# A change to a kernel

A Trainium2 kernel in raw Bass. Each change is traced through the code before it is run; then its result is given, and at the end why.

## The kernel

This version passes the check below.

~~~python
from contextlib import ExitStack
import numpy as np
import concourse.bass as bass
from concourse import mybir
P = 128
F = 32
S = 512
HALF = F // 2
N_SMALL = 8
N_GATHER = F - N_SMALL
GROUP = 16
CHUNKS = GROUP * N_GATHER // P
N_GROUPS = S // GROUP
RING = 18
BATCH = 64
GPB = BATCH // GROUP
N_BATCH = S // BATCH
QUADS = BATCH // 4
BLOCK = 128
N_BLOCK = S // BLOCK
KT = 4
T_SLOTS = 3
SHIFT = [(r + HALF) % F for r in range(F)]
ALU = mybir.AluOpType
ACT = mybir.ActivationFunctionType
F32 = mybir.dt.float32
F16 = mybir.dt.float16
BF16 = mybir.dt.bfloat16
I32 = mybir.dt.int32
U16 = mybir.dt.uint16
U8 = mybir.dt.uint8
def small_features(rows):
    return sorted(sorted(range(F), key=lambda f: (rows[f], f))[:N_SMALL])
def build(nc, rows, table, gather_ids, gather_base, small_ids, row_ids, low_mask, dense_mask,
          dense, identity, w1, b1, w2, b2, w3, out):
    small = small_features(rows)
    first_row = [sum(rows[:f]) for f in range(F)]
    H1 = w1.shape[2]
    H2 = w2.shape[2]
    M1, M2 = H1 // P, H2 // P
    RPP = row_ids.shape[1]
    small_parts = [rows[f] // RPP for f in small]
    with ExitStack() as ctx:
        def sb(name, shape, dt=F32):
            return ctx.enter_context(nc.sbuf_tensor(name, shape, dt))
        def psum(name, shape):
            return ctx.enter_context(nc.psum_tensor(name, shape, F32))
        def sem(name):
            return ctx.enter_context(nc.semaphore(name))
        ident = sb("ident", [P, P])
        raw_ids = sb("raw_ids", [P, N_GROUPS * CHUNKS], I32)
        base_ids = sb("base_ids", [P, N_GROUPS * CHUNKS], I32)
        row_of = sb("row_of", [P, N_GROUPS * CHUNKS], I32)
        rows_in = sb("rows_in", [P, RING, CHUNKS, P])
        small_bc = sb("small_bc", [P, N_SMALL, S], I32)
        small_half = sb("small_half", [P, 2, S], F16)
        row_num = sb("row_num", [P, RPP])
        tab = sb("tab", [P, T_SLOTS, RPP, P])
        tab_top = tab[:].rearrange("p b r d -> p b (r d)").bitcast(BF16).rearrange(
            "p b (r d h) -> p b r d h", d=P, h=2)[:, :, :, :, 1]
        tab_byte = tab[:].rearrange("p b r d -> p b (r d)").bitcast(U8).rearrange(
            "p b (w y) -> p b w y", y=4)
        byte1 = sb("byte1", [P, 2, RPP * P], BF16)
        byte0 = sb("byte0", [P, 2, RPP * P], BF16)
        onehot = sb("onehot", [P, 2, RPP, S], BF16)
        et_padded = sb("et_padded", [P, HALF + S * F])
        et = et_padded[:, HALF:].rearrange("p (s f) -> p s f", f=F)
        et_top = et_padded[:, HALF:].bitcast(BF16).rearrange("p (s f h) -> p s f h", f=F, h=2)
        et_low = et_padded[:, HALF:].bitcast(U16).rearrange("p (s f h) -> p s f h", f=F, h=2)
        mask_low = sb("mask_low", [P, HALF], I32)
        mask_dense = sb("mask_dense", [P, KT], I32)
        dense_at = sb("dense_at", [P, KT, S])
        own = sb("own", [P, 2, QUADS, F])
        packed = sb("packed", [P, 2, QUADS, HALF])
        z = sb("z", [P, 2, KT, BLOCK])
        w1_sb = sb("w1_sb", [P, KT, H1])
        w2_sb = sb("w2_sb", [P, M1, H2])
        w3_sb = sb("w3_sb", [P, M2])
        b1_sb = sb("b1_sb", [P, M1])
        b2_sb = sb("b2_sb", [P, M2])
        h1 = sb("h1", [P, M1, BLOCK])
        h2 = sb("h2", [P, M2, BLOCK])
        y_sb = sb("y_sb", [1, S])
        turned = psum("turned", [P, 2, 512])
        dots = psum("dots", [P, QUADS, 4, F])
        h1_ps = psum("h1_ps", [P, M1, BLOCK])
        h2y_ps = psum("h2y_ps", [P, 4, BLOCK])
        picked = dots[:].rearrange("p (b h c) s f -> p b h (c s f)", b=2, h=2)
        ids_loaded = sem("ids_loaded")
        rows_known = sem("rows_known")
        small_loaded = [sem(f"small_loaded{i}") for i in range(2)]
        consts_loaded = sem("consts_loaded")
        weights_loaded = sem("weights_loaded")
        dense_zeroed = sem("dense_zeroed")
        dense_loaded = sem("dense_loaded")
        tab_loaded = [sem(f"tab_loaded{i}") for i in range(T_SLOTS)]
        gathered = [sem(f"gathered{i}") for i in range(RING)]
        small_halved = sem("small_halved")
        onehot_made = sem("onehot_made")
        small_picked = sem("small_picked")
        small_placed = sem("small_placed")
        transposed = sem("transposed")
        placed_dve = sem("placed_dve")
        placed_act = sem("placed_act")
        products_done = sem("products_done")
        bytes_dve = sem("bytes_dve")
        bytes_act = sem("bytes_act")
        own_copied = sem("own_copied")
        shifted = sem("shifted")
        packed_ready = sem("packed_ready")
        spread_act = sem("spread_act")
        spread_dve = sem("spread_dve")
        z_ready = sem("z_ready")
        l1_done = sem("l1_done")
        h1_ready = sem("h1_ready")
        l2_done = sem("l2_done")
        h2_ready = sem("h2_ready")
        l3_done = sem("l3_done")
        y_copied = sem("y_copied")
        out_stored = sem("out_stored")
        block = ctx.enter_context(nc.Block())
        @block.sync
        def _(sp):
            sp.dma_start(raw_ids[:], gather_ids).then_inc(ids_loaded, 16)
            sp.dma_start(base_ids[:], gather_base).then_inc(ids_loaded, 16)
            def load_table(i):
                r0 = first_row[small[i]]
                n = small_parts[i]
                sp.dma_start(tab[0:n, i % T_SLOTS],
                             table[r0:r0 + n * RPP, :].rearrange("(p r) d -> p r d", r=RPP)
                             ).then_inc(tab_loaded[i % T_SLOTS], 16)
            load_table(0)
            sp.dma_start(small_bc[:, 1:, :], small_ids[1:, :].partition_broadcast(P)
                         ).then_inc(small_loaded[1], 16)
            for i in range(1, T_SLOTS):
                load_table(i)
            sp.dma_start(ident[:], identity).then_inc(consts_loaded, 16)
            sp.dma_start(mask_low[:], low_mask).then_inc(consts_loaded, 16)
            sp.dma_start(mask_dense[:], dense_mask).then_inc(consts_loaded, 16)
            sp.wait_ge(dense_zeroed, 1)
            for a in range(HALF):
                row = 32 * (a // KT) + a
                sp.dma_start(dense_at[row:row + 1, a % KT, :], dense[a:a + 1, :]
                             ).then_inc(dense_loaded, 16)
            for i in range(T_SLOTS, N_SMALL):
                sp.wait_ge(small_picked, i - T_SLOTS + 1)
                load_table(i)
            for dst, src in ((w1_sb, w1), (w2_sb, w2), (w3_sb, w3), (b1_sb, b1), (b2_sb, b2)):
                sp.dma_start(dst[:], src).then_inc(weights_loaded, 16)
            sp.wait_ge(y_copied, N_BLOCK)
            sp.dma_start(out, y_sb[:]).then_inc(out_stored, 16)
            sp.wait_ge(out_stored, 16)
        @block.gpsimd
        def _(pool):
            pool.wait_ge(rows_known, 1)
            for g in range(N_GROUPS):
                if g >= RING:
                    pool.wait_ge(transposed, g - RING + 1)
                for c in range(CHUNKS):
                    n = g * CHUNKS + c
                    nc.gpsimd.indirect_dma_start(
                        out=rows_in[:, g % RING, c, :], out_offset=None, in_=table,
                        in_offset=bass.IndirectOffsetOnAxis(ap=row_of[:, n:n + 1], axis=0)
                    ).then_inc(gathered[g % RING], 16)
        def place_group(copy, g):
            return copy(et[:, g * GROUP:(g + 1) * GROUP, 0:N_GATHER],
                        turned[:, g % 2, 0:GROUP * N_GATHER].rearrange("p (s f) -> p s f", s=GROUP))
        def spread(copy, k, q, s):
            col = (k % 2) * BATCH + s * QUADS
            return copy(z[32 * q:32 * q + 32, (k // 2) % 2, :, col:col + QUADS],
                        packed[32 * s:32 * s + 32, k % 2, :, KT * q:KT * q + KT]
                        .rearrange("p c k -> p k c"))
        @block.tensor
        def _(pe):
            for i in range(N_SMALL):
                pe.wait_ge(tab_loaded[i % T_SLOTS], 16 * (i // T_SLOTS + 1))
                if i >= 2:
                    pe.wait_ge(small_placed, 2 * (i - 1))
                n = small_parts[i]
                for r in range(RPP):
                    pe.wait_ge(onehot_made, i * RPP + r + 1)
                    nc.tensor.matmul(picked[:, i % 2, 0, :], tab_top[0:n, i % T_SLOTS, r],
                                     onehot[0:n, i % 2, r, :],
                                     start=(r == 0), stop=(r == RPP - 1))
                pe.wait_ge(bytes_dve, i + 1)
                pe.wait_ge(bytes_act, i + 1)
                for r in range(RPP):
                    for byte in (byte1, byte0):
                        mm = nc.tensor.matmul(picked[:, i % 2, 1, :],
                                              byte[0:n, i % 2, r * P:(r + 1) * P],
                                              onehot[0:n, i % 2, r, :],
                                              start=(r == 0 and byte is byte1),
                                              stop=(r == RPP - 1 and byte is byte0))
                mm.then_inc(small_picked, 1)
            def transpose_batch(k):
                for g in range(k * GPB, (k + 1) * GPB):
                    if g == 0:
                        pe.wait_ge(consts_loaded, 48)
                    pe.wait_ge(gathered[g % RING], 16 * CHUNKS * (g // RING + 1))
                    if g >= 2:
                        pe.wait_ge((placed_dve, placed_act)[g % 2], g // 2)
                    for c in range(CHUNKS):
                        mm = nc.tensor.transpose(turned[:, g % 2, c * P:(c + 1) * P],
                                                 rows_in[:, g % RING, c, :], ident[:])
                    mm.then_inc(transposed, 1)
            def products(k):
                if k == 0:
                    pe.wait_ge(small_placed, 2 * N_SMALL)
                else:
                    pe.wait_ge(own_copied, 4 * k)
                for g in range(k * GPB, (k + 1) * GPB):
                    pe.wait_ge((placed_dve, placed_act)[g % 2], g // 2 + 1)
                    for c in range((g % GPB) * 4, (g % GPB) * 4 + 4):
                        s0 = k * BATCH + 4 * c
                        four = et_padded[:, HALF + s0 * F:HALF + (s0 + 4) * F]
                        mm = nc.tensor.matmul(dots[:, c], four, four, start=True, stop=True)
                mm.then_inc(products_done, 1)
            def layer1(b):
                if b == 0:
                    pe.wait_ge(weights_loaded, 16 * 5)
                pe.wait_ge(z_ready, 2 * (b + 1))
                if b >= 1:
                    pe.wait_ge(h1_ready, M1 * b)
                for m in range(M1):
                    for t in range(KT):
                        mm = nc.tensor.matmul(h1_ps[:, m, :], w1_sb[:, t, m * P:(m + 1) * P],
                                              z[:, b % 2, t, :], start=(t == 0), stop=(t == KT - 1))
                mm.then_inc(l1_done, 1)
            def layers23(b):
                pe.wait_ge(h1_ready, M1 * (b + 1))
                if b >= 1:
                    pe.wait_ge(y_copied, b)
                for m in range(M2):
                    for t in range(M1):
                        mm = nc.tensor.matmul(h2y_ps[:, m, :], w2_sb[:, t, m * P:(m + 1) * P],
                                              h1[:, t, :], start=(t == 0), stop=(t == M1 - 1))
                mm.then_inc(l2_done, 1)
                pe.wait_ge(h2_ready, M2 * (b + 1))
                for t in range(M2):
                    mm = nc.tensor.matmul(h2y_ps[0:1, M2, :], w3_sb[:, t:t + 1], h2[:, t, :],
                                          start=(t == 0), stop=(t == M2 - 1))
                mm.then_inc(l3_done, 1)
            for k in range(N_BATCH):
                transpose_batch(k)
                if k >= 2:
                    if k % 2 == 0:
                        layer1(k // 2 - 1)
                    else:
                        layers23(k // 2 - 1)
                products(k)
            layer1(N_BLOCK - 1)
            layers23(N_BLOCK - 1)
        @block.scalar
        def _(act):
            act.dma_start(small_bc[:, 0:1, :], small_ids[0:1, :].partition_broadcast(P)
                          ).then_inc(small_loaded[0], 16)
            act.dma_start(row_num[:], row_ids).then_inc(small_loaded[0], 16)
            def place_small(i):
                act.wait_ge(small_picked, i + 1)
                nc.scalar.copy(et_top[:, :, N_GATHER + i, 1], picked[:, i % 2, 0, :]
                               ).then_inc(small_placed, 1)
                nc.scalar.copy(et_low[:, :, N_GATHER + i, 0], picked[:, i % 2, 1, :]
                               ).then_inc(small_placed, 1)
            for i in range(N_SMALL):
                if i == 0:
                    act.wait_ge(small_loaded[0], 32)
                if i == 1:
                    act.wait_ge(small_loaded[1], 16)
                if i >= 2:
                    act.wait_ge(onehot_made, RPP * (i - 1))
                nc.scalar.copy(small_half[:, i % 2, :], small_bc[:, i, :]).then_inc(small_halved, 1)
                act.wait_ge(tab_loaded[i % T_SLOTS], 16 * (i // T_SLOTS + 1))
                if i >= 2:
                    act.wait_ge(small_picked, i - 1)
                nc.scalar.mul(byte1[0:small_parts[i], i % 2, :], tab_byte[0:small_parts[i], i % T_SLOTS, :, 1], 256.0
                              ).then_inc(bytes_act, 1)
                if i >= 1:
                    place_small(i - 1)
            place_small(N_SMALL - 1)
            def relu1(b):
                act.wait_ge(l1_done, b + 1)
                if b >= 1:
                    act.wait_ge(l2_done, b)
                if b == 0:
                    act.wait_ge(weights_loaded, 16 * 5)
                for m in range(M1):
                    nc.scalar.activation(h1[:, m, :], h1_ps[:, m, :], ACT.Relu,
                                         bias=b1_sb[:, m:m + 1]).then_inc(h1_ready, 1)
            for k in range(N_BATCH):
                for g in range(k * GPB + 1, (k + 1) * GPB, 2):
                    act.wait_ge(transposed, g + 1)
                    place_group(nc.scalar.copy, g).then_inc(placed_act, 1)
                if k >= 2 and k % 2 == 0:
                    relu1(k // 2 - 1)
                act.wait_ge(products_done, k + 1)
                if k >= 2:
                    act.wait_ge(packed_ready, k - 1)
                for s in range(4):
                    nc.scalar.copy(own[32 * s:32 * s + 32, k % 2], dots[32 * s:32 * s + 32, :, s, :]
                                   ).then_inc(own_copied, 1)
                act.wait_ge(packed_ready, k + 1)
                if k % 2 == 0 and k // 2 >= 2:
                    act.wait_ge(l1_done, k // 2 - 1)
                for s in (0, 1):
                    for q in range(4):
                        spread(nc.scalar.copy, k, q, s).then_inc(spread_act, 1)
            relu1(N_BLOCK - 1)
        @block.vector
        def _(dve):
            nc.vector.memset(dense_at[:], 0.0).then_inc(dense_zeroed, 1)
            dve.wait_ge(ids_loaded, 32)
            nc.vector.tensor_tensor(row_of[:], raw_ids[:], base_ids[:], ALU.add
                                    ).then_inc(rows_known, 1)
            for i in range(N_SMALL):
                dve.wait_ge(small_halved, i + 1)
                if i >= 2:
                    dve.wait_ge(small_picked, i - 1)
                for r in range(RPP):
                    nc.vector.tensor_scalar(onehot[:, i % 2, r, :], small_half[:, i % 2, :],
                                            row_num[:, r:r + 1], None, ALU.is_equal
                                            ).then_inc(onehot_made, 1)
                dve.wait_ge(tab_loaded[i % T_SLOTS], 16 * (i // T_SLOTS + 1))
                nc.vector.tensor_copy(byte0[0:small_parts[i], i % 2, :], tab_byte[0:small_parts[i], i % T_SLOTS, :, 0]
                                      ).then_inc(bytes_dve, 1)
            def relu2(b):
                dve.wait_ge(l2_done, b + 1)
                if b >= 1:
                    dve.wait_ge(l3_done, b)
                if b == 0:
                    dve.wait_ge(weights_loaded, 16 * 5)
                for m in range(M2):
                    nc.vector.tensor_scalar(h2[:, m, :], h2y_ps[:, m, :], b2_sb[:, m:m + 1], 0.0,
                                            ALU.add, ALU.max).then_inc(h2_ready, 1)
                dve.wait_ge(l3_done, b + 1)
                nc.vector.tensor_copy(y_sb[0:1, b * BLOCK:(b + 1) * BLOCK], h2y_ps[0:1, M2, :]
                                      ).then_inc(y_copied, 1)
            for k in range(N_BATCH):
                for g in range(k * GPB, (k + 1) * GPB, 2):
                    dve.wait_ge(transposed, g + 1)
                    place_group(nc.vector.tensor_copy, g).then_inc(placed_dve, 1)
                if k >= 3 and k % 2 == 1:
                    relu2(k // 2 - 1)
                if k == 0:
                    dve.wait_ge(consts_loaded, 48)
                    dve.wait_ge(dense_loaded, 16 * HALF)
                dve.wait_ge(own_copied, 4 * (k + 1))
                if k >= 2:
                    dve.wait_ge(spread_act, 8 * (k - 1))
                    dve.wait_ge(spread_dve, 8 * (k - 1))
                nc.vector.stream_shuffle(packed[:, k % 2], own[:, k % 2, :, HALF:F], SHIFT
                                         ).then_inc(shifted, 1)
                dve.wait_ge(shifted, k + 1)
                nc.vector.copy_predicated(packed[:, k % 2],
                                          mask_low[:].unsqueeze(1).broadcast_to([P, QUADS, HALF]),
                                          own[:, k % 2, :, 0:HALF]).then_inc(packed_ready, 1)
                dve.wait_ge(packed_ready, k + 1)
                if k % 2 == 0 and k // 2 >= 2:
                    dve.wait_ge(l1_done, k // 2 - 1)
                for s in (2, 3):
                    for q in range(4):
                        spread(nc.vector.tensor_copy, k, q, s).then_inc(spread_dve, 1)
                dve.wait_ge(spread_act, 8 * (k + 1))
                dve.wait_ge(spread_dve, 8 * (k + 1))
                half = slice((k % 2) * BATCH, (k % 2 + 1) * BATCH)
                nc.vector.copy_predicated(
                    z[:, (k // 2) % 2, :, half],
                    mask_dense[:].unsqueeze(2).broadcast_to([P, KT, BATCH]),
                    dense_at[:, :, k * BATCH:(k + 1) * BATCH]).then_inc(z_ready, 1)
            relu2(N_BLOCK - 1)
def layout_constants(rows):
    gather_feats = [f for f in range(F) if f not in small_features(rows)]
    order = gather_feats + small_features(rows)
    first_row = np.concatenate([[0], np.cumsum(rows)[:-1]]).astype(np.int32)
    base = np.tile(first_row[gather_feats], S).reshape(N_GROUPS * CHUNKS, P).T
    pair = {}
    n = 0
    for i in range(F):
        for j in range(i + 1, F):
            pair[i, j] = n
            n += 1
    w1_rows = np.zeros((P, KT), np.int64)
    low_mask = np.zeros((P, HALF), np.int32)
    dense_mask = np.zeros((P, KT), np.int32)
    for a in range(HALF):
        q, k = a // KT, a % KT
        for r in range(F):
            if r == a:
                w1_rows[32 * q + r, k] = n + a
                dense_mask[32 * q + r, k] = 1
                continue
            lo, hi = (HALF + a, HALF + r) if r < a else (a, r)
            f, g = sorted((order[lo], order[hi]))
            w1_rows[32 * q + r, k] = pair[f, g]
            if r > a:
                low_mask[r::32, a] = 1
    return gather_feats, base, w1_rows, low_mask, dense_mask
def kernel(**inputs):
    import concourse.bacc as _bacc
    from concourse.bass_utils import run_bass_kernel_spmd as _run
    x = {k: np.asarray(v) for k, v in inputs.items()}
    tables = [x[f"tbl_{f}"] for f in range(F)]
    rows = [t.shape[0] for t in tables]
    small = small_features(rows)
    rpp = -(-max(rows[f] for f in small) // P)
    gather_feats, base, w1_rows, low_mask, dense_mask = layout_constants(rows)
    ids = x["ids"]
    def sample_order(a):
        return a.reshape(*a.shape[:-1], N_BATCH, QUADS, 4).swapaxes(-1, -2).reshape(a.shape)
    def tiles(w):
        return w.reshape(w.shape[0] // P, P, -1).transpose(1, 0, 2)
    arrays = {
        "table": np.concatenate(tables, axis=0),
        "gather_ids": ids[:, gather_feats].reshape(N_GROUPS * CHUNKS, P).T,
        "gather_base": base,
        "small_ids": ids[:, small].T,
        "row_ids": (np.arange(P)[:, None] * rpp + np.arange(rpp)).astype(np.float32),
        "low_mask": low_mask,
        "dense_mask": dense_mask,
        "dense": sample_order(x["dense_ctx"].T),
        "identity": np.eye(P, dtype=np.float32),
        "w1": x["W_top1"][w1_rows],
        "b1": x["b_top1"].reshape(-1, P).T,
        "w2": tiles(x["W_top2"]),
        "b2": x["b_top2"].reshape(-1, P).T,
        "w3": x["W_top3"].reshape(-1, P).T,
    }
    nc = _bacc.Bacc("TRN2", target_bir_lowering=False, num_devices=1)
    args = []
    for name, a in arrays.items():
        a = arrays[name] = np.ascontiguousarray(a)
        args.append(nc.dram_tensor(name, a.shape, mybir.dt.from_np(a.dtype), kind="ExternalInput").ap())
    out = nc.dram_tensor("out", (1, S), F32, kind="ExternalOutput").ap()
    build(nc, rows, *args, out)
    y = _run(nc, [arrays], core_ids=[0]).results[0]["out"]
    return y.reshape(N_BATCH, 4, QUADS).swapaxes(1, 2).reshape(S, 1)
~~~

## The check

Each version is built for the chip and then run in the instruction-level simulator with its race detector on. The run must end, and the outputs must be finite and agree with the reference within bounds. A version can fail by a data race, a semaphore race, a deadlock, NaN or inf, wrong values, a read of memory that it has not written, or a refusal by the build. The simulator fills memory that was never written with NaN and refuses most reads of bytes that still belong to an earlier tile.

## Change 1, to the kernel above

~~~diff
--- before.py
+++ after.py
@@ -105,7 +105,8 @@
         products_done = sem("products_done")
         bytes_dve = sem("bytes_dve")
         bytes_act = sem("bytes_act")
-        own_copied = sem("own_copied")
+        own_act = sem("own_act")
+        own_dve = sem("own_dve")
         shifted = sem("shifted")
         packed_ready = sem("packed_ready")
         spread_act = sem("spread_act")
@@ -165,6 +166,8 @@
         def place_group(copy, g):
             return copy(et[:, g * GROUP:(g + 1) * GROUP, 0:N_GATHER],
                         turned[:, g % 2, 0:GROUP * N_GATHER].rearrange("p (s f) -> p s f", s=GROUP))
+        def own_block(copy, k, s):
+            return copy(own[32 * s:32 * s + 32, k % 2], dots[32 * s:32 * s + 32, :, s, :])
         def spread(copy, k, q, s):
             col = (k % 2) * BATCH + s * QUADS
             return copy(z[32 * q:32 * q + 32, (k // 2) % 2, :, col:col + QUADS],
@@ -207,7 +210,8 @@
                 if k == 0:
                     pe.wait_ge(small_placed, 2 * N_SMALL)
                 else:
-                    pe.wait_ge(own_copied, 4 * k)
+                    pe.wait_ge(own_act, 2 * k)
+                    pe.wait_ge(own_dve, 2 * k)
                 for g in range(k * GPB, (k + 1) * GPB):
                     pe.wait_ge((placed_dve, placed_act)[g % 2], g // 2 + 1)
                     for c in range((g % GPB) * 4, (g % GPB) * 4 + 4):
@@ -215,18 +219,20 @@
                         four = et_padded[:, HALF + s0 * F:HALF + (s0 + 4) * F]
                         mm = nc.tensor.matmul(dots[:, c], four, four, start=True, stop=True)
                 mm.then_inc(products_done, 1)
-            def layer1(b):
-                if b == 0:
-                    pe.wait_ge(weights_loaded, 16 * 5)
-                pe.wait_ge(z_ready, 2 * (b + 1))
-                if b >= 1:
-                    pe.wait_ge(h1_ready, M1 * b)
-                for m in range(M1):
+            def layer1(b, half):
+                if half == 0:
+                    if b == 0:
+                        pe.wait_ge(weights_loaded, 16 * 5)
+                    pe.wait_ge(z_ready, 2 * (b + 1))
+                    if b >= 1:
+                        pe.wait_ge(h1_ready, M1 * b)
+                for m in range(half * M1 // 2, (half + 1) * M1 // 2):
                     for t in range(KT):
                         mm = nc.tensor.matmul(h1_ps[:, m, :], w1_sb[:, t, m * P:(m + 1) * P],
                                               z[:, b % 2, t, :], start=(t == 0), stop=(t == KT - 1))
-                mm.then_inc(l1_done, 1)
-            def layers23(b):
+                if half == 1:
+                    mm.then_inc(l1_done, 1)
+            def layer2(b):
                 pe.wait_ge(h1_ready, M1 * (b + 1))
                 if b >= 1:
                     pe.wait_ge(y_copied, b)
@@ -235,21 +241,32 @@
                         mm = nc.tensor.matmul(h2y_ps[:, m, :], w2_sb[:, t, m * P:(m + 1) * P],
                                               h1[:, t, :], start=(t == 0), stop=(t == M1 - 1))
                 mm.then_inc(l2_done, 1)
+            def layer3(b):
                 pe.wait_ge(h2_ready, M2 * (b + 1))
                 for t in range(M2):
                     mm = nc.tensor.matmul(h2y_ps[0:1, M2, :], w3_sb[:, t:t + 1], h2[:, t, :],
                                           start=(t == 0), stop=(t == M2 - 1))
                 mm.then_inc(l3_done, 1)
+            transpose_batch(0)
             for k in range(N_BATCH):
-                transpose_batch(k)
-                if k >= 2:
+                products(k)
+                b = k // 2 - 1
+                if b >= 0:
                     if k % 2 == 0:
-                        layer1(k // 2 - 1)
+                        layer1(b, 0)
                     else:
-                        layers23(k // 2 - 1)
-                products(k)
-            layer1(N_BLOCK - 1)
-            layers23(N_BLOCK - 1)
+                        layer2(b)
+                if k + 1 < N_BATCH:
+                    transpose_batch(k + 1)
+                if b >= 0:
+                    if k % 2 == 0:
+                        layer1(b, 1)
+                    else:
+                        layer3(b)
+            layer1(N_BLOCK - 1, 0)
+            layer1(N_BLOCK - 1, 1)
+            layer2(N_BLOCK - 1)
+            layer3(N_BLOCK - 1)
         @block.scalar
         def _(act):
             act.dma_start(small_bc[:, 0:1, :], small_ids[0:1, :].partition_broadcast(P)
@@ -277,33 +294,42 @@
                 if i >= 1:
                     place_small(i - 1)
             place_small(N_SMALL - 1)
+            def place(k):
+                for g in range(k * GPB + 1, (k + 1) * GPB, 2):
+                    act.wait_ge(transposed, g + 1)
+                    place_group(nc.scalar.copy, g).then_inc(placed_act, 1)
             def relu1(b):
+                if b == 0:
+                    act.wait_ge(weights_loaded, 16 * 5)
                 act.wait_ge(l1_done, b + 1)
                 if b >= 1:
                     act.wait_ge(l2_done, b)
-                if b == 0:
-                    act.wait_ge(weights_loaded, 16 * 5)
                 for m in range(M1):
                     nc.scalar.activation(h1[:, m, :], h1_ps[:, m, :], ACT.Relu,
                                          bias=b1_sb[:, m:m + 1]).then_inc(h1_ready, 1)
-            for k in range(N_BATCH):
-                for g in range(k * GPB + 1, (k + 1) * GPB, 2):
-                    act.wait_ge(transposed, g + 1)
-                    place_group(nc.scalar.copy, g).then_inc(placed_act, 1)
-                if k >= 2 and k % 2 == 0:
-                    relu1(k // 2 - 1)
+            def take_own(k):
                 act.wait_ge(products_done, k + 1)
                 if k >= 2:
                     act.wait_ge(packed_ready, k - 1)
-                for s in range(4):
-                    nc.scalar.copy(own[32 * s:32 * s + 32, k % 2], dots[32 * s:32 * s + 32, :, s, :]
-                                   ).then_inc(own_copied, 1)
+                for s in (0, 1):
+                    own_block(nc.scalar.copy, k, s).then_inc(own_act, 1)
+            def spread_half(k):
                 act.wait_ge(packed_ready, k + 1)
                 if k % 2 == 0 and k // 2 >= 2:
                     act.wait_ge(l1_done, k // 2 - 1)
                 for s in (0, 1):
                     for q in range(4):
                         spread(nc.scalar.copy, k, q, s).then_inc(spread_act, 1)
+            place(0)
+            for k in range(N_BATCH):
+                take_own(k)
+                if k + 2 < N_BATCH:
+                    place(k + 1)
+                spread_half(k)
+                if k + 2 == N_BATCH:
+                    place(k + 1)
+                if k >= 2 and k % 2 == 0:
+                    relu1(k // 2 - 1)
             relu1(N_BLOCK - 1)
         @block.vector
         def _(dve):
@@ -322,28 +348,28 @@
                 dve.wait_ge(tab_loaded[i % T_SLOTS], 16 * (i // T_SLOTS + 1))
                 nc.vector.tensor_copy(byte0[0:small_parts[i], i % 2, :], tab_byte[0:small_parts[i], i % T_SLOTS, :, 0]
                                       ).then_inc(bytes_dve, 1)
+            def place(k):
+                for g in range(k * GPB, (k + 1) * GPB, 2):
+                    dve.wait_ge(transposed, g + 1)
+                    place_group(nc.vector.tensor_copy, g).then_inc(placed_dve, 1)
             def relu2(b):
                 dve.wait_ge(l2_done, b + 1)
                 if b >= 1:
                     dve.wait_ge(l3_done, b)
-                if b == 0:
-                    dve.wait_ge(weights_loaded, 16 * 5)
                 for m in range(M2):
                     nc.vector.tensor_scalar(h2[:, m, :], h2y_ps[:, m, :], b2_sb[:, m:m + 1], 0.0,
                                             ALU.add, ALU.max).then_inc(h2_ready, 1)
+            def keep_y(b):
                 dve.wait_ge(l3_done, b + 1)
                 nc.vector.tensor_copy(y_sb[0:1, b * BLOCK:(b + 1) * BLOCK], h2y_ps[0:1, M2, :]
                                       ).then_inc(y_copied, 1)
-            for k in range(N_BATCH):
-                for g in range(k * GPB, (k + 1) * GPB, 2):
-                    dve.wait_ge(transposed, g + 1)
-                    place_group(nc.vector.tensor_copy, g).then_inc(placed_dve, 1)
-                if k >= 3 and k % 2 == 1:
-                    relu2(k // 2 - 1)
-                if k == 0:
-                    dve.wait_ge(consts_loaded, 48)
-                    dve.wait_ge(dense_loaded, 16 * HALF)
-                dve.wait_ge(own_copied, 4 * (k + 1))
+            def take_own(k):
+                dve.wait_ge(products_done, k + 1)
+                for s in (2, 3):
+                    own_block(nc.vector.tensor_copy, k, s).then_inc(own_dve, 1)
+            def pack(k):
+                dve.wait_ge(own_act, 2 * (k + 1))
+                dve.wait_ge(own_dve, 2 * (k + 1))
                 if k >= 2:
                     dve.wait_ge(spread_act, 8 * (k - 1))
                     dve.wait_ge(spread_dve, 8 * (k - 1))
@@ -353,6 +379,7 @@
                 nc.vector.copy_predicated(packed[:, k % 2],
                                           mask_low[:].unsqueeze(1).broadcast_to([P, QUADS, HALF]),
                                           own[:, k % 2, :, 0:HALF]).then_inc(packed_ready, 1)
+            def spread_half(k):
                 dve.wait_ge(packed_ready, k + 1)
                 if k % 2 == 0 and k // 2 >= 2:
                     dve.wait_ge(l1_done, k // 2 - 1)
@@ -366,7 +393,25 @@
                     z[:, (k // 2) % 2, :, half],
                     mask_dense[:].unsqueeze(2).broadcast_to([P, KT, BATCH]),
                     dense_at[:, :, k * BATCH:(k + 1) * BATCH]).then_inc(z_ready, 1)
+            place(0)
+            dve.wait_ge(consts_loaded, 48)
+            dve.wait_ge(dense_loaded, 16 * HALF)
+            dve.wait_ge(weights_loaded, 16 * 5)
+            for k in range(N_BATCH):
+                b = k // 2 - 1
+                take_own(k)
+                if b >= 0 and k % 2 == 1:
+                    relu2(b)
+                pack(k)
+                if k + 2 < N_BATCH:
+                    place(k + 1)
+                spread_half(k)
+                if k + 2 == N_BATCH:
+                    place(k + 1)
+                if b >= 0 and k % 2 == 1:
+                    keep_y(b)
             relu2(N_BLOCK - 1)
+            keep_y(N_BLOCK - 1)
 def layout_constants(rows):
     gather_feats = [f for f in range(F) if f not in small_features(rows)]
     order = gather_feats + small_features(rows)
~~~

### Trace

**Step 1. The hunks.**
- H1: `own_copied` becomes `own_act` and `own_dve`.
- H2: `own_block` copies `dots` quadrant s (PSUM) to `own`.
- H3: `products` waits on `own_act` and `own_dve` at 2k.
- H4: `layer1` splits into halves over `h1_ps`; `layers23` splits into `layer2` and `layer3`.
- H5: PE order becomes T0, then per k: P(k), L1a or L2, T(k+1), L1b or L3.
- H6: ACT order is place(0), then own(k), place(k+1), spread(k), relu1. At k=6 place comes after spread. ACT copies s=0,1 only.
- H7: DVE gains `take_own` (s=2,3), `keep_y` and `pack`; the waits on constants and weights are hoisted before the loop.

Constants: N_BATCH=8, GPB=4, N_BLOCK=4, CHUNKS=3, N_GROUPS=32. M1 and M2 come from the reference shapes, which are left out.

**Step 2. Do the own counts match?** Each engine adds 2 per batch. `products(k)` waits for 2k on both, so all reads of `dots` for batch k-1 have finished before it is overwritten. `pack(k)` waits for 2(k+1) on both. The last values are 16 and 16. Each semaphore has a single incrementing engine.

**Step 3. Do ACT and DVE collide in `dots`?** `dots` is [128,16,4,32] fp32, which is 8192 bytes or 4 banks. Both engines start on `products_done >= k+1` and read columns in all four banks. ACT reads partitions 0–63 (s=0,1) and DVE reads 64–127 (s=2,3). The Trainium skill, "PSUM — Partial Sum Buffer", states that two engines collide on the same bank and quadrant, and that different quadrants of one bank ran clean when measured. The quadrant sets {0,1} and {2,3} are disjoint. The DVE copy has one PSUM input and an SBUF fp32 output on the same partitions, which is a legal operand pair.

**Step 4. Is the DVE write of `own[64:128, k%2]` ordered after the readers of batch k-2?** DVE `take_own` has no `packed_ready` wait. The readers are the shuffle and `copy_predicated` of `pack(k-2)`. `spread_half(k-2)` runs `dve.wait_ge(packed_ready, k + 1)`, which has value k-1 and precedes `take_own(k)` in the DVE stream. The shuffle is covered by `dve.wait_ge(shifted, ...)`. ACT keeps `act.wait_ge(packed_ready, k - 1)`.

**Step 5. `turned` and `et`.** T(k+1) for group g waits for `placed_*` >= g//2, that is the placement of g-2. Group 4 waits for `placed_dve` 2 and group 5 for `placed_act` 2, both from place(0). Group 6 waits for `placed_dve` 3, which is group 4 inside DVE place(1). `products(k)` waits for g//2+1 per group. DVE reads `turned` bank 0 and ACT reads bank 1. place(k+1) writes `et` rows of batch k+1 only, and P(k) reads rows of batch k.

**Step 6. Progress, k=0 and 1.** T0 and place(0) complete, and P0 runs after `small_placed` 16. T1 needs group 4 placed by DVE. DVE runs own(0), then pack(0), which needs `own_act` 2, given by ACT right after P0. DVE then reaches place(1). ACT's place(1) needs `transposed` 6 and 8. PE issues group 6 after DVE places 4, and group 7 after ACT places 5. ACT spread(0) then runs, DVE's wait for `spread_act` 8 passes, and `z_ready` becomes 1. k=1 repeats this and gives `z_ready` 2. The hoisted `weights_loaded` wait needs SP to pass `small_picked` 5, which the earlier small phase supplies.

**Step 7. Progress, k=2 and 3.** PE runs P2, then L1a(0), which needs `z_ready` 2 from DVE spread(1). That spread needs only T2, already issued, and ACT spread(1). T3 follows with the placements, then L1b gives `l1_done` 1. ACT runs relu1(0) after spread(2), and neither spread(2) waits on `l1_done`, since k//2 is 1. P3 needs the placements of 12–15 and the own counts of 6. L2(0) needs `h1_ready` M1 from relu1(0), which precedes ACT own(3). DVE runs own(3), relu2(0) on `l2_done` 1, then pack(3) on `own_act` 8, then place(4). T4 completes. L3(0) needs `h2_ready` M2, already given. keep_y(0) follows spread(3), so no cycle forms.

**Step 8. Progress, k=4 to 7.** spread(4) waits for `l1_done` 1, set at k=2. spread(6) waits for 2, set at k=4. These guard the slot of `z` against its last reader. L2(1) at k=5 waits for `y_copied` 1 from k=3.

At k=6, PE runs P6 and L1a(2), which needs `z_ready` 6 from spread(5). Groups 28 and 29 go out, and group 30 waits for `placed_dve` 15. DVE runs spread(6) first, needing `spread_act` 56. ACT's spread(6) needs only `packed_ready` 7 and `l1_done` 2, and it also precedes ACT's place(7). Both engines then place, T7 ends, L1b gives `l1_done` 3, and relu1(2) runs.

At k=7 neither place condition holds (9<8 and 9==8 are false). In the tail, L1(3) waits for `z_ready` 8 and `h1_ready` 3·M1. L2(3) waits for `y_copied` 3, then relu2(3), L3(3) and keep_y(3) give 4, the value SP waits for.

**Step 9. Does the split break accumulation in `h1_ps`?** The cut falls between values of m, so every group from t=0 to t=3 is issued whole. `half * M1 // 2` parses as (half·M1)//2 and covers 0..M1-1. The transposes in between write `turned`, a separate tensor. A later `start=True` clears bits only and leaves finished data in place. The second half carries no waits, but the first half's waits precede it in the PE stream. `l1_done` sits on the last matmul. The Trainium skill, "TensorE: Matmul & The Clock Gate", states that matmuls complete in program order, so this increment covers both halves. relu1 reads only after it.

**Step 10. `h2y_ps`, one bank of 2048 bytes.** L2(b) writes after `y_copied` b. keep_y(b-1) follows `l3_done` b, which follows `h2_ready`, so all earlier reads are done. relu2(b) reads after `l2_done` b+1. L3(b) writes after `h2_ready` M2(b+1), which counts every relu2 read. keep_y reads after `l3_done` b+1. The rewrite of `h2` waits for `l3_done` b and the rewrite of `h1` for `l2_done` b.

**Step 11. Removed waits, `packed`, `z` and the gather ring.** relu2's `weights_loaded` wait and the k==0 waits on constants and dense data reappear before the DVE loop, ahead of pack(0). `pack` keeps the spread waits at 8(k-1). The final `copy_predicated` into `z` keeps both waits at 8(k+1). The ring waits are unchanged, and the groups are still transposed in order 0..31. No buffer was added.

**Step 12. Weighing.** No cycle, count mismatch or unwritten read turned up, and the arithmetic is the same in a new order. The riskiest new access is the simultaneous ACT and DVE read of the four banks of `dots`. It is closed by the slices `32 * s:32 * s + 32` with s in (0,1) against (2,3), which are disjoint quadrants. A detector that guards whole banks would report a bank conflict there, and the Trainium skill does not say how finely the simulator checks. The forecast is a pass, with that conflict as the remaining risk.

Verdict before the run: it passes the check (chance of passing: 66 in 100).

### Result

The version passed the check.

## Why change 1 passed

A near version failed with a data race:

~~~text
PsumBankConflict: PSUM bank conflict (core 0): DVE READ(h1_ps) and the earlier Activation READ(h1_ps) both use PSUM bank 6, partitions 0-31, and nothing orders them: the earlier instruction is Activation instruction #74 and engine DVE is only synchronized with Activation instructions through #72.
Prior Instruction I-1275 : ACT Activation out=[dt.float32@h1_set+128:[[512, 128], [1, 128]]] in=[dt.float32@h1_ps_set+128:[[512, 128], [1, 128]], dt.float32@b1_sb_set+1:[[4, 128], [1, 1]], 1, 0] func=ActivationFunctionType.Relu  update:S[h1_act]++1
[cut]
~~~

From that version to this one (the hunks that bear on the fault; 3 others are left out):

~~~diff
--- before.py
+++ after.py
@@ -227,6 +226,5 @@
                     pe.wait_ge(z_ready, 2 * (b + 1))
                     if b >= 1:
-                        pe.wait_ge(h1_act, 2 * b)
-                        pe.wait_ge(h1_dve, 2 * b)
+                        pe.wait_ge(h1_ready, M1 * b)
                 for m in range(half * M1 // 2, (half + 1) * M1 // 2):
                     for t in range(KT):
@@ -308,7 +305,7 @@
                 if b >= 1:
                     act.wait_ge(l2_done, b)
-                for m in (0, 1):
+                for m in range(M1):
                     nc.scalar.activation(h1[:, m, :], h1_ps[:, m, :], ACT.Relu,
-                                         bias=b1_sb[:, m:m + 1]).then_inc(h1_act, 1)
+                                         bias=b1_sb[:, m:m + 1]).then_inc(h1_ready, 1)
             def take_own(k):
                 act.wait_ge(products_done, k + 1)
@@ -356,11 +353,4 @@
                     dve.wait_ge(transposed, g + 1)
                     place_group(nc.vector.tensor_copy, g).then_inc(placed_dve, 1)
-            def relu1(b):
-                dve.wait_ge(l1_done, b + 1)
-                if b >= 1:
-                    dve.wait_ge(l2_done, b)
-                for m in (2, 3):
-                    nc.vector.tensor_scalar(h1[:, m, :], h1_ps[:, m, :], b1_sb[:, m:m + 1], 0.0,
-                                            ALU.add, ALU.max).then_inc(h1_dve, 1)
             def relu2(b):
                 dve.wait_ge(l2_done, b + 1)
~~~

The rule comes from the Trainium skill, "PSUM — Partial Sum Buffer": two engines may not use the same bank and 32-partition quadrant at once, reads against reads included, while different quadrants of one bank may be used together. The message agrees, since it names a bank and a partition range.

The weakest place is `own_block`, where ACT and DVE both read the four banks of `dots` after `products_done`, unordered against each other. The slice `dots[32 * s:32 * s + 32, :, s, :]`, with `s in (0, 1)` on ACT and `s in (2, 3)` on DVE, gives partitions 0–63 and 64–127, so no quadrant is shared.

The near version split `relu1` by columns instead: `for m in (0, 1)` on ACT and `for m in (2, 3)` on DVE. The message shows rows of 512 fp32 in `h1_ps`, one 2 KiB bank, and `h1_ps[:, m, :]` spans all 128 partitions. Both engines started on `l1_done` and met in "PSUM bank 6, partitions 0-31". I-1275 reads at offset 128, which is m=1; the DVE read is likely m=2. This version keeps `for m in range(M1)` on ACT alone, and PE rewrites `h1_ps` only after `pe.wait_ge(h1_ready, M1 * b)`. A run on the chip: not run.

The trace in hindsight. Step 3 decided it: the reads of `dots` fall in disjoint quadrants. The doubt in step 12 about how finely the simulator guards PSUM is settled for the simulator only: the shared banks of `dots` passed, and the near version's message names a bank together with "partitions 0-31". Steps 7 to 10 carried M1 and M2 as symbols because the shapes are left out; the message now gives M1 = 4, with `h1_ps` in one bank, which step 9 did not state but its argument about cleared bits covers. M2 is still not printed.

To carry over. When the evacuation of a PSUM tensor is split between ScalarE and VectorE, work out the bank and the 32-partition quadrants of each engine's slice. A split by quadrant is allowed, while a split by columns inside one bank needs a semaphore between the two engines.
